# A change to a kernel

A Trainium2 kernel in Tile for eight cores. Each change is traced through the code before it is run; then its result is given, and at the end why.

## The inputs

From the reference program:

~~~python
kernel_name = 'mk_macaron_d1_jaxref_r4_713f3a'
~~~

The reference program's inputs, by name, type and shape, before any split over the cores:

~~~text
L0_attn_x: bfloat16 [8, 512, 256]
L0_attn_Wqkv: bfloat16 [4, 768, 256]
L0_attn_bqkv: bfloat16 [4, 768]
L0_attn_Wo: bfloat16 [4, 256, 256]
L0_attn_bo: bfloat16 [4, 256]
L0_ffn_Wc: bfloat16 [256, 32, 4]
L0_ffn_bc: bfloat16 [32, 4]
L0_ffn_W1: bfloat16 [32, 4, 256, 32]
L0_ffn_b1: bfloat16 [32, 4, 32]
L0_ffn_W2: bfloat16 [32, 4, 256, 32]
L0_ffn_b2: bfloat16 [32, 4, 256]
~~~

## The kernel

This version passes the check below. Lines that stand in the diff are not repeated here, as marked.

~~~python
from concourse import mybir
from concourse.masks import make_identity
from concourse.libnrt import PhysicalAddress, logical_to_physical_core_id
from concourse.replica_groups import get_dma_mask_from_physical
CH = ("core_a", "core_b", "hbm")
BF = mybir.dt.bfloat16
F32 = mybir.dt.float32
ALU = mybir.AluOpType
ACTF = mybir.ActivationFunctionType
AX = mybir.AxisListType
ENG = mybir.EngineType
def input_shard_spec():
    return {
        "L0_attn_x": (CH, None, None),
        "L0_ffn_W1": (CH, None, None, None),
        "L0_ffn_W2": (CH, None, None, None),
        "L0_attn_Wqkv": (("core_a", "core_b"), "hbm", None),
        "L0_attn_Wo": (("core_a", "core_b"), "hbm", None),
    }
def kernel(tc, ins, outs):
    nc = tc.nc
    x = ins["L0_attn_x"]
    out = outs[0]
    with (
        tc.sbuf_pool(name="per", bufs=1) as per,
        tc.sbuf_pool(name="wk", bufs=2) as wk,
        tc.psum_pool(name="ps", bufs=1) as ps,
    ):
        turn = {"A": 0, "B": 0}
        ring = {"A": ("S", "T"), "B": ("Q", "C", "K", "C")}
        nbuf = {"S": 2, "T": 2, "C": 2, "Q": 1, "K": 1}
        def bank(tag, dt=F32, shape=None):
            shape = shape or ([128, 512] if dt == F32 else [128, 1024])
            if tag in turn:
                r = ring[tag]
                t = r[turn[tag] % len(r)]
                turn[tag] += 1
# ... lines 38 to 43 stand in the diff
        nc.scalar.dma_start(out=xb[:], in_=x[0].rearrange("(k p) d -> p k d", p=128))
        wc = per.tile([128, 2, 128], BF, name="wc")
        nc.sync.dma_start(out=wc[:], in_=ins["L0_ffn_Wc"][:, :, :].rearrange("(h p) e s -> p h (e s)", p=128))
        w2s = per.tile([128, 16, 64], BF, name="w2s")
        nc.sync.dma_start(out=w2s[:], in_=ins["L0_ffn_W2"][:, :, :, :].rearrange("e s (p h) f -> p (e s) (h f)", h=2))
        tieL = per.tile([3, 128], BF, name="tieL")
# ... lines 50 to 59 stand in the diff
        ident = per.tile([128, 128], BF, name="ident")
        warm = per.tile([1, 1], F32, name="warm")
        nc.vector.memset(warm[:], 0.0)
        nc.scalar.activation(warm[:], warm[:], ACTF.Exp)
        mhalf = per.tile([128, 1], F32, name="mhalf")
        nc.vector.memset(mhalf[:], -0.5)
        pmat = per.tile([128, 4, 128], BF, name="pmat")
        nc.vector.memset(pmat[:], 0.0)
        tieF = per.tile([3, 32], F32, name="tieF")
        tieV = per.tile([3, 32], F32, name="tieV")
        tieH = per.tile([3, 32], BF, name="tieH")
        tieR = per.tile([3, 32], BF, name="tieR")
        masks = per.tile([128, 2], F32, name="masks")
        auxm = per.tile([128, 2], F32, name="auxm")
# ... lines 74 to 80 stand in the diff
        x1 = per.tile([128, 4, 256], F32, name="x1")
        x2 = per.tile([128, 4, 256], F32, name="x2")
        xaT = per.tile([128, 2, 4, 128], BF, name="xaT")
# ... lines 84 to 139 stand in the diff
                    for h in range(2):
                        nc.tensor.transpose(pt[:, (e * 2 + h) * 128:(e * 2 + h + 1) * 128],
                                            w2r[:, e, h].rearrange("p s f -> p (s f)"), ident[:])
                nc.scalar.copy(w2m[:].rearrange("q e (p h) -> q e h p", h=2),
                               pt[:].rearrange("q (e h p) -> q e h p", e=4, h=2))
                incs.append(send(1, W2, w2m[:].rearrange("p a b -> p (a b)")))
                wam = per.tile([128, 4, 2, 128], BF, name="wam")
                pt = bank("A", BF)
                for c in range(4):
# ... lines 149 to 211 stand in the diff
                        nc.tensor.matmul(gb[k][j][:, h, :], xn[32 * j:32 * j + 32, k, h::2],
                                         perm[32 * j:32 * j + 32, k, :], start=True, stop=True)
# ... lines 214 to 257 stand in the diff
                        nc.tensor.matmul(rb[:, e8 * 64:(e8 + 1) * 64], W2v[:, e, 128 * h:128 * h + 128],
# ... lines 259 to 269 stand in the diff
                    for j in range(4):
                        nc.tensor.transpose(tb[:, (h * 4 + j) * 128:(h * 4 + j + 1) * 128], rpT[h][:, 4 * k + j, :], ident[:])
                rp[k] = wk.tile([128, 2, 4, 128], BF, name="rp", tag="rp", bufs=4)
# ... lines 273 to 307 stand in the diff
            kb = bank("K")
            for g in (2, 3, 0, 1):
                R_, c = 2 * i + g // 3, g % 3
                for h in range(2):
                    o = qb[:, g, :] if g < 2 else kb[:, (g - 2) * 128:(g - 1) * 128]
                    nc.tensor.matmul(o, WAv[:, R_, c, h, :], xaT[:, h, i, :], start=(h == 0), stop=(h == 1))
            qkb[i] = (qb, kb)
        def kq_out(i):
            qb, kb = qkb[i]
            q0 = wk.tile([128, 2, 2, 128], BF, name="q0", tag="q0", bufs=3)
            kx = wk.tile([128, 2, 2, 128], BF, name="kx", tag="kx", bufs=4)
            for u in range(2):
                nc.scalar.activation(kx[:, u].rearrange("p b t -> p (b t)"), kb[:, 0:256], ACTF.Identity,
                                     bias=auxm[:, u:u + 1], scale=masks[:, u:u + 1])
                nc.vector.scalar_tensor_tensor(q0[:, u], qb[:], masks[:, u:u + 1],
                                               bqm[:, u, :, i:i + 1].to_broadcast([128, 2, 128]), ALU.mult, ALU.add)
# ... lines 324 to 346 stand in the diff
                nc.vector.tensor_reduce(mpads[i][:, :, 32 * r + 16:32 * r + 16 + 129:128].rearrange("p u b -> p b u"),
                                        s1[i, w][r2][:].rearrange("p (b u k) -> p b u k", b=2, u=2), AX.X, ALU.max, negate=True)
        def shift(i):
            mts[i] = bank("C", BF, [128, 512])
            for u in range(2):
                for b in range(2):
                    nc.tensor.transpose(mts[i][:, (u * 2 + b) * 128:(u * 2 + b + 1) * 128],
                                        mpads[i][:, u, 16 * u + b * 128:16 * u + b * 128 + 128], ident[:])
        def shift_out(i):
# ... lines 356 to 370 stand in the diff
                    for u in range(2):
                        sl = (b * 2 + u) * 128
                        hd = 8 * b + 2 * r + u
                        nc.tensor.matmul(obs[i][:, hd, :], pTs[i, r][:, sl:sl + 128], vps[i][:, hd, :], start=True, stop=True)
        def weigh_out(i):
            ob = obs[i]
            rc = wk.tile([128, 16], F32, name="rc", tag="rc")
            nc.vector.reciprocal(rc[:], ob[:, :, 16])
            o = wk.tile([128, 16, 16], BF, name="o", tag="o")
            nc.vector.tensor_tensor(o[:], ob[:, :, 0:16], rc[:].unsqueeze(2).to_broadcast([128, 16, 16]), ALU.mult)
            os_[i] = o
        def turn_o(i):
            ot = bank("C", BF, [128, 256])
            for h in range(2):
                nc.tensor.transpose(ot[:, h * 128:(h + 1) * 128], os_[i][:, 8 * h:8 * h + 8, :].rearrange("p a b -> p (a b)"), ident[:])
            oT = wk.tile([128, 2, 128], BF, name="oT", tag="oT")
            nc.scalar.copy(oT[:].rearrange("p h m -> p (h m)"), ot[:])
            oTs[i] = oT
        def project(i):
            ybs[i] = bank("C", shape=[128, 256])
            for h in range(2):
                nc.tensor.matmul(ybs[i][:].rearrange("p (c e) -> p c e", c=2), oTs[i][:, h, :], WAv[:, 2 * i:2 * i + 2, 3, h, :],
                                 start=(h == 0), stop=(h == 1))
        def project_out(i):
            nc.scalar.copy(Y[:, i, :], ybs[i][:])
# ... lines 396 to 427 stand in the diff
                nc.tensor.matmul(ub[k][:], pmat[r, i, :], Y[r, i, :], start=False, stop=(i == 3))
        def residual(k):
# ... lines 430 to 436 stand in the diff
                    rank = arm.logical % 8
                    phys = [logical_to_physical_core_id(arm.logical - rank + r, arm.node_id_4) for r in range(8)]
                    mask = [get_dma_mask_from_physical(p, phys[0]) for p in phys]
                    if rank:
                        pa = PhysicalAddress.from_phys(phys[0])
                        cc.remote_dma(ys[j][:, rank, :], ym[j][:], remote_sem=cc.sems[j], pid=pa.pnc, routing_id=pa.rid,
                                      dma_engine_mask=mask[rank])
                    else:
                        cc.wait_inc(cc.sems[j], sum(m.bit_count() for m in mask[1:]), acquire=[ys[j][:]])
            with tc.If(pid == 0):
# ... lines 447 to 449 stand in the diff
~~~

## The check

Each version is built for the chip and then run in the instruction-level simulator with its race detector on. The run must end, and the outputs must be finite and agree with the reference within bounds. A version can fail by a data race, a semaphore race, a deadlock, NaN or inf, wrong values, a read of memory that it has not written, or a refusal by the build. The simulator fills memory that was never written with NaN and refuses most reads of bytes that still belong to an earlier tile. Tile gives a tile its slot at its first write; tiles of one tag take their slots in the order in which the code first writes them, while other ready work may be reordered; a deadlock over slots is found when the kernel is built.

## Change 1, to the kernel above

~~~diff
--- before.py
+++ after.py
@@ -38,6 +38,8 @@
                 tag = t
             return ps.tile(shape, dt, name="bk" + tag, tag=tag, bufs=nbuf[tag])
         pid = nc.sync.partition_id()
+        order = tc.manual_schedule(engines={ENG.PE, ENG.DVE, ENG.Activation, ENG.Pool})
+        order.__enter__()
         w1s = per.tile([128, 16, 64], BF, name="w1s")
         nc.sync.dma_start(out=w1s[:], in_=ins["L0_ffn_W1"][:, :, :, :].rearrange("e s (p h) f -> p (e s) (h f)", h=2))
         xb = per.tile([128, 4, 256], BF, name="xb")
@@ -50,10 +52,16 @@
         nc.vector.memset(tieL[:], 1.0)
         nc.sync.dma_start(out=tieL[0:1, :], in_=ins["L0_ffn_bc"][:, :].rearrange("e s -> (e s)").unsqueeze(0))
         was = per.tile([128, 4, 256], BF, name="was")
+        nc.sync.dma_start(out=was[:, 0:3, :], in_=ins["L0_attn_Wqkv"][0].rearrange("(c p) d -> p c d", p=128))
+        nc.scalar.dma_start(out=was[:, 3, :], in_=ins["L0_attn_Wo"][0])
         b1 = per.tile([32, 128], BF, name="b1")
+        nc.sync.dma_start(out=b1[:], in_=ins["L0_ffn_b1"][:, :, :].rearrange("e s f -> e (s f)"))
         b2 = per.tile([128, 256], BF, name="b2")
+        nc.sync.dma_start(out=b2[:], in_=ins["L0_ffn_b2"][:, :, :].rearrange("e s d -> (e s) d"))
         bqkv = per.tile([4, 768], BF, name="bqkv")
+        nc.scalar.dma_start(out=bqkv[:], in_=ins["L0_attn_bqkv"][:, :])
         bo = per.tile([128, 256], BF, name="bo")
+        nc.scalar.dma_start(out=bo[:], in_=ins["L0_attn_bo"][:, :].unsqueeze(0).to_broadcast([32, 4, 256]))
         W1 = per.tile([128, 8, 1024], BF, name="W1")
         W2 = per.tile([128, 8, 1024], BF, name="W2")
         WA = per.tile([128, 8, 1024], BF, name="WA")
@@ -74,7 +82,8 @@
         ablk = per.tile([128, 32, 4, 16], BF, name="ablk")
         dmask = per.tile([128, 64], BF, name="dmask")
         sel = per.tile([128, 32, 4], BF, name="sel")
-        onesel = per.tile([4, 4, 128], BF, name="onesel")
+        bvD = per.tile([128, 2, 4, 128], BF, name="bvD")
+        bop = per.tile([128, 256], BF, name="bop")
         bqm = per.tile([128, 2, 2, 4], F32, name="bqm")
         mpads = [per.tile([128, 2, 272], BF, name=f"mpad{j}") for j in range(4)]
         vps = [per.tile([128, 16, 17], BF, name=f"vp{j}") for j in range(4)]
@@ -84,56 +93,75 @@
         Y = per.tile([128, 4, 256], BF, name="Y")
         ym = [per.tile([128, 256], BF, name=f"ym{j}") for j in range(4)]
         ys = [per.tile([128, 8, 256], BF, name=f"ys{j}") for j in range(4)]
-        def layernorm(src, xn, k, on_act=False):
+        lns = {}
+        def ln_stats(src, k):
             st = wk.tile([128, 6], F32, name="st", tag="st", bufs=4)
             nc.vector.bn_stats(st[:], src[:, k, :])
-            mv = wk.tile([128, 2], F32, name="mv", tag="mv", bufs=4)
+            mv = wk.tile([128, 2], F32, name="mv", tag="mv", bufs=5)
             nc.vector.bn_aggr(mv[:], st[:])
             ve = wk.tile([128, 1], F32, name="ve", tag="ve", bufs=4)
             nc.vector.tensor_scalar(ve[:], mv[:, 1:2], 1e-5, None, ALU.add)
-            rs = wk.tile([128, 1], F32, name="rs", tag="rs", bufs=4)
+            rs = wk.tile([128, 1], F32, name="rs", tag="rs", bufs=5)
             nc.gpsimd.tensor_tensor(rs[:], ve[:], mhalf[:], ALU.pow)
-            if on_act:
-                nb = wk.tile([128, 1], F32, name="nb", tag="nb", bufs=4)
-                nc.vector.scalar_tensor_tensor(nb[:], mv[:, 0:1], -1.0, rs[:], ALU.mult, ALU.mult)
-                nc.scalar.activation(xn[:, k, :], src[:, k, :], ACTF.Identity, bias=nb[:], scale=rs[:])
-            else:
-                nc.vector.tensor_scalar(xn[:, k, :], src[:, k, :], mv[:, 0:1], rs[:], ALU.subtract, ALU.mult)
+            lns[k] = (mv, rs)
+        def ln_dve(src, xn, k):
+            mv, rs = lns[k]
+            nc.vector.tensor_scalar(xn[:, k, :], src[:, k, :], mv[:, 0:1], rs[:], ALU.subtract, ALU.mult)
+        def ln_act(src, xn, k):
+            mv, rs = lns[k]
+            nb = wk.tile([128, 1], F32, name="nb", tag="nb", bufs=4)
+            nc.vector.scalar_tensor_tensor(nb[:], mv[:, 0:1], -1.0, rs[:], ALU.mult, ALU.mult)
+            nc.scalar.activation(xn[:, k, :], src[:, k, :], ACTF.Identity, bias=nb[:], scale=rs[:])
         def transposed(xn, k):
             pt = bank("B", BF, [128, 2, 128])
             for h in range(2):
                 nc.tensor.transpose(pt[:, h, :], xn[:, k, h * 128:(h + 1) * 128], ident[:])
             return pt
         xn1 = wk.tile([128, 4, 256], BF, name="xn", tag="xn")
-        with tc.manual_schedule(engines={ENG.Pool}):
-            make_identity(nc, ident[:])
-            nc.gpsimd.iota(tieF[:], pattern=[[1, 32]], base=0, channel_multiplier=0, allow_small_or_imprecise_dtypes=True)
-            for k in range(4):
-                v = pmat[32 * k:32 * k + 32]
-                nc.gpsimd.affine_select(out=v, in_=v, compare_op=ALU.not_equal, fill=1.0, base=0,
-                                        pattern=[[-1, 4], [1, 128]], channel_multiplier=-4)
-            w1m = per.tile([128, 4, 2, 4, 32], BF, name="w1m")
-            nc.vector.tensor_copy(w1m[:].rearrange("p e h s f -> p e s h f"),
-                                  w1s[:].rearrange("p (e s) (h f) -> p e s h f", s=4, h=2))
+        make_identity(nc, ident[:])
+        nc.gpsimd.iota(tieF[:], pattern=[[1, 32]], base=0, channel_multiplier=0, allow_small_or_imprecise_dtypes=True)
+        for k in range(4):
+            v = pmat[32 * k:32 * k + 32]
+            nc.gpsimd.affine_select(out=v, in_=v, compare_op=ALU.not_equal, fill=1.0, base=0,
+                                    pattern=[[-1, 4], [1, 128]], channel_multiplier=-4)
+        nc.vector.memset(dmask[:], 0.0)
+        for s in range(4):
+            nc.vector.memset(dmask[32 * s:32 * s + 32, 16 * s:16 * s + 16], 1.0)
+        nc.vector.tensor_scalar(tieV[:], tieF[:], 1e-6 / 31.0, None, ALU.mult)
+        nc.vector.tensor_copy(tieH[:], tieV[:])
+        nc.vector.tensor_sub(tieR[:], tieV[:], tieH[:])
+        nc.vector.tensor_copy(tieR[0:2, :], tieH[0:2, :])
+        nc.vector.memset(tieR[0:1, :], 1.0)
+        idv = ident[:].rearrange("p (r q c) -> p q r c", r=4, q=2)
+        for q in range(2):
+            nc.vector.tensor_reduce(masks[:, q:q + 1], idv[:, q], AX.XY, ALU.add)
+            nc.vector.tensor_reduce(auxm[:, q:q + 1], idv[:, 1 - q, :, 0:1], AX.XY, ALU.add)
+        for k in range(4):
+            s = slice(32 * k, 32 * k + 32)
+            nc.vector.tensor_copy(sel[s], ident[s, 32 * k:32 * k + 4].unsqueeze(1).to_broadcast([32, 32, 4]))
+        nc.vector.memset(ablk[:], 0.0)
+        w1m = per.tile([128, 4, 2, 4, 32], BF, name="w1m")
+        nc.vector.tensor_copy(w1m[:].rearrange("p e h s f -> p e s h f"),
+                              w1s[:].rearrange("p (e s) (h f) -> p e s h f", s=4, h=2))
+        W1v = W1[:].rearrange("p r (e h q) -> p (r e) h q", e=4, h=2)
+        W2v = W2[:].rearrange("p r (e d) -> p (r e) d", e=4)
+        WAv = WA[:].rearrange("p r (c h q) -> p r c h q", c=4, h=2)
+        def startup_tail():
             with tc.collective(replica_groups=[list(range(8))], shared_outs=[W1[:], W2[:], WA[:]], sems=3) as cc:
                 def send(j, dst, src):
                     return cc.remote_dma_broadcast_einops(dst[:], src, remote_sem=cc.sems[j], repeat="R p f -> S p R f")
                 incs = [send(0, W1, w1m[:].rearrange("p a b c d -> p (a b c d)"))]
-                late = [(was[:, 0:3, :], ins["L0_attn_Wqkv"][0].rearrange("(c p) d -> p c d", p=128), was[0:1, 0, 0:1]),
-                        (was[:, 3, :], ins["L0_attn_Wo"][0], was[0:1, 3, 0:1]),
-                        (b1[:], ins["L0_ffn_b1"][:, :, :].rearrange("e s f -> e (s f)"), b1[0:1, 0:1]),
-                        (b2[:], ins["L0_ffn_b2"][:, :, :].rearrange("e s d -> (e s) d"), b2[0:1, 0:1]),
-                        (bqkv[:], ins["L0_attn_bqkv"][:, :], bqkv[0:1, 0:1]),
-                        (bo[:], ins["L0_attn_bo"][:, :].unsqueeze(0).to_broadcast([32, 4, 256]), bo[0:1, 0:1])]
-                for d, i, t in late:
-                    nc.vector.tensor_copy(t, w1m[0:1, 0, 0, 0, 0:1])
-                for d, i, t in late:
-                    nc.sync.dma_start(out=d, in_=i)
-                for k in range(4):
-                    layernorm(xb, xn1, k)
+                ln_stats(xb, 0)
+                ln_stats(xb, 1)
+                ln_dve(xb, xn1, 0)
+                ln_stats(xb, 2)
+                ln_dve(xb, xn1, 1)
+                ln_stats(xb, 3)
+                ln_dve(xb, xn1, 2)
                 w2r = per.tile([128, 4, 2, 4, 32], BF, name="w2r")
                 nc.vector.tensor_copy(w2r[:].rearrange("p e h s f -> p e s h f"),
                                       w2s[:].rearrange("p (e s) (h f) -> p e s h f", s=4, h=2))
+                ln_dve(xb, xn1, 3)
                 w2m = per.tile([128, 4, 256], BF, name="w2m")
                 pt = bank("A", BF)
                 for e in range(4):
@@ -149,63 +177,49 @@
                     for h in range(2):
                         nc.tensor.transpose(pt[:, (c * 2 + h) * 128:(c * 2 + h + 1) * 128],
                                             was[:, c, h * 128:(h + 1) * 128], ident[:])
-                nc.scalar.copy(wam[:].rearrange("q c h p -> q (c h p)"), pt[:])
+                nc.vector.tensor_copy(wam[:].rearrange("q c h p -> q (c h p)"), pt[:])
+                nc.gpsimd.memset(bvD[:], 0.0)
                 incs.append(send(2, WA, wam[:].rearrange("p a b c -> p (a b c)")))
                 for d, inc, sem in zip((W1, W2, WA), incs, cc.sems):
                     cc.wait_inc(sem, inc, acquire=[d[:]])
             for j in range(4):
                 nc.gpsimd.memset(mpads[j][:], 0.0)
                 nc.gpsimd.memset(vps[j][:], 1.0)
-        W1v = W1[:].rearrange("p r (e h q) -> p (r e) h q", e=4, h=2)
-        W2v = W2[:].rearrange("p r (e d) -> p (r e) d", e=4)
-        WAv = WA[:].rearrange("p r (c h q) -> p r c h q", c=4, h=2)
-        nc.vector.tensor_scalar(tieV[:], tieF[:], 1e-6 / 31.0, None, ALU.mult)
-        nc.vector.tensor_copy(tieH[:], tieV[:])
-        nc.vector.tensor_sub(tieR[:], tieV[:], tieH[:])
-        nc.vector.tensor_copy(tieR[0:2, :], tieH[0:2, :])
-        nc.vector.memset(tieR[0:1, :], 1.0)
-        nc.vector.memset(dmask[:], 0.0)
-        for s in range(4):
-            nc.vector.memset(dmask[32 * s:32 * s + 32, 16 * s:16 * s + 16], 1.0)
-        nc.vector.memset(ablk[:], 0.0)
-        idv = ident[:].rearrange("p (r q c) -> p q r c", r=4, q=2)
-        for q in range(2):
-            nc.vector.tensor_reduce(masks[:, q:q + 1], idv[:, q], AX.XY, ALU.add)
-            nc.vector.tensor_reduce(auxm[:, q:q + 1], idv[:, 1 - q, :, 0:1], AX.XY, ALU.add)
-        for k in range(4):
-            s = slice(32 * k, 32 * k + 32)
-            nc.vector.tensor_copy(sel[s], ident[s, 32 * k:32 * k + 4].unsqueeze(1).to_broadcast([32, 32, 4]))
-        nc.vector.tensor_copy(onesel[:], ident[0:4, 0:4].unsqueeze(2).to_broadcast([4, 4, 128]))
-        def ffn(src, dst, xn=None, pre=None, post=None):
-            normed = xn is not None
-            if not normed:
-                xn = wk.tile([128, 4, 256], BF, name="xn", tag="xn")
+            pb = bank("A", BF, [128, 4, 4])
+            for j, g in enumerate((0, 1, 4, 5)):
+                nc.tensor.transpose(pb[:, j, :], bqkv[0:4, g * 128:(g + 1) * 128], ident[0:4, 0:4])
+            for u in range(2):
+                nc.vector.tensor_scalar(bqm[:, u], pb[:, 0:2, :], masks[:, u:u + 1], None, ALU.mult)
+            for i in range(4):
+                nc.vector.tensor_copy(bvD[:, :, i, i::32], pb[:, 2:4, i:i + 1].to_broadcast([128, 2, 4]))
+        startup_tail()
+        def ffn(src, dst, xn, pre=None, post=None):
+            normed = pre is None
             permT = wk.tile([128, 512], BF, name="permT", tag="permT")
             perm = wk.tile([128, 4, 128], BF, name="perm", tag="perm")
             G = wk.tile([128, 2, 128, 16], BF, name="G", tag="G", bufs=1)
-            wb, gb = {}, {}
-            def route(k):
-                if not normed:
-                    pre(k)
-                    layernorm(src, xn, k)
+            wb, gb, xnT, ib = {}, {}, {}, {}
+            def turn(k):
                 wb[k] = bank("B")
                 pt = wb[k][:, 0:128].bitcast(BF)
                 for h in range(2):
                     nc.tensor.transpose(pt[:, h * 128:(h + 1) * 128], xn[:, k, h * 128:(h + 1) * 128], ident[:])
-                xnT = wk.tile([128, 2, 128], BF, name="xnT", tag="xnT", bufs=4)
-                nc.scalar.copy(xnT[:].rearrange("p h t -> p (h t)"), pt)
+                xnT[k] = wk.tile([128, 2, 128], BF, name="xnT", tag="xnT", bufs=4)
+                nc.scalar.copy(xnT[k][:].rearrange("p h t -> p (h t)"), pt)
+            def logits(k):
                 lg = wb[k][:, 128:256].rearrange("p (n t) -> p n t", t=32)
                 nc.tensor.matmul(lg, tieL[:], tieR[:].unsqueeze(1).to_broadcast([3, 4, 32]), start=True, stop=False)
                 for h in range(2):
-                    nc.tensor.matmul(lg, wc[:, h, :], xnT[:, h, :], start=False, stop=(h == 1))
+                    nc.tensor.matmul(lg, wc[:, h, :], xnT[k][:, h, :], start=False, stop=(h == 1))
                 mx = wk.tile([128, 4], F32, name="mx", tag="mx", bufs=4)
                 nc.vector.tensor_reduce(mx[:], lg, AX.X, ALU.max)
                 nc.vector.tensor_tensor(permT[:, 128 * k:128 * k + 128].rearrange("p (n t) -> p n t", t=32), lg,
                                         mx[:].unsqueeze(2).to_broadcast([128, 4, 32]), ALU.is_equal)
-            def gather(k):
+            def choose(k):
                 pp = wb[k][:, 256:320].bitcast(BF)
                 nc.tensor.transpose(pp, permT[:, k * 128:(k + 1) * 128], ident[:])
                 nc.scalar.copy(perm[:, k, :], pp)
+            def gather(k):
                 gb[k] = [bank("A", shape=[128, 2, 128]) for _ in range(4)]
                 for h in range(2):
                     for j in range(4):
@@ -214,44 +228,72 @@
             def spread(k):
                 for j in range(4):
                     o = G[:, :, :, 4 * k + j]
-                    if (normed and j % 2) or (not normed and (k < 3 or j % 2)):
+                    if j % 2:
                         nc.scalar.copy(o, gb[k][j][:])
                     else:
                         nc.vector.tensor_copy(o, gb[k][j][:])
-            route(0)
-            route(1)
+            def bias(eb):
+                ib[eb] = bank("B")
+                nc.tensor.matmul(ib[eb][:], b1[:], ident[0:32, 8 * eb:8 * eb + 8].unsqueeze(2).to_broadcast([32, 8, 64]),
+                                 start=True, stop=False)
+            def pre_a(k):
+                if not normed:
+                    pre(k)
+                    ln_stats(src, k)
+            def pre_b(k):
+                if not normed:
+                    ln_act(src, xn, k)
+            pre_a(0)
+            pre_a(1)
+            pre_b(0)
+            turn(0)
+            pre_a(2)
+            pre_b(1)
+            turn(1)
+            pre_a(3)
+            logits(0)
+            pre_b(2)
+            turn(2)
+            choose(0)
+            logits(1)
+            pre_b(3)
+            turn(3)
             gather(0)
-            route(2)
+            choose(1)
+            bias(0)
+            logits(2)
             spread(0)
             gather(1)
-            route(3)
+            choose(2)
+            bias(1)
+            logits(3)
             spread(1)
             gather(2)
+            choose(3)
+            bias(2)
             spread(2)
             gather(3)
+            bias(3)
             spread(3)
             for eb in range(4):
-                ib = bank("B")
-                nc.tensor.matmul(ib[:], b1[:], ident[0:32, 8 * eb:8 * eb + 8].unsqueeze(2).to_broadcast([32, 8, 64]),
-                                 start=True, stop=False)
                 for e8 in range(8):
                     e = eb * 8 + e8
                     for h in range(2):
-                        nc.tensor.matmul(ib[:, e8 * 64:(e8 + 1) * 64], W1v[:, e, h, :],
+                        nc.tensor.matmul(ib[eb][:, e8 * 64:(e8 + 1) * 64], W1v[:, e, h, :],
                                          G[:, h, 4 * e:4 * e + 4, :].rearrange("p s n -> p (s n)"),
                                          start=False, stop=(h == 1 and e8 == 7))
                 if eb % 2:
-                    iv = ib[:].rearrange("p (e s n) -> p e s n", e=8, s=4)
+                    iv = ib[eb][:].rearrange("p (e s n) -> p e s n", e=8, s=4)
                     for s in range(4):
                         nc.scalar.activation(ablk[32 * s:32 * s + 32, eb * 8:eb * 8 + 8, s, :],
                                              iv[32 * s:32 * s + 32, :, s, :], ACTF.Relu)
                 else:
                     nc.vector.scalar_tensor_tensor(ablk[:, eb * 8:eb * 8 + 8].rearrange("p e s n -> p e (s n)"),
-                                                   ib[:].rearrange("p (e q) -> p e q", e=8), 0.0,
+                                                   ib[eb][:].rearrange("p (e q) -> p e q", e=8), 0.0,
                                                    dmask[:].unsqueeze(1).to_broadcast([128, 8, 64]), ALU.max, ALU.mult)
             rpT = [wk.tile([128, 16, 128], BF, name=f"rpT{h}", tag=f"rpT{h}", bufs=1) for h in range(2)]
-            for h in range(2):
-                for eb in range(4):
+            for eb in range(4):
+                for h in range(2):
                     rb = bank("A" if h == 0 else "B")
                     for e8 in range(8):
                         e = eb * 8 + e8
@@ -259,11 +301,11 @@
                                          ablk[:, e].rearrange("p s n -> p (s n)"), start=True, stop=True)
                     o = rpT[h][:, :, eb * 32:eb * 32 + 32].rearrange("p n e -> p e n")
                     i = rb[:].rearrange("p (e n) -> p e n", n=16)
-                    if eb % 2 or (h == 1 and eb == 2):
+                    if h:
                         nc.scalar.copy(o, i)
                     else:
                         nc.vector.tensor_copy(o, i)
-            rp = {}
+            rp, sb = {}, {}
             def back(k):
                 tb = bank("A", BF)
                 for h in range(2):
@@ -273,35 +315,53 @@
                 cp = nc.scalar.copy if k % 2 else nc.vector.tensor_copy
                 cp(rp[k][:].rearrange("p h j d -> p (h j d)"), tb[:])
             def scatter(k):
-                sb = bank("B", shape=[128, 256])
-                nc.tensor.matmul(sb[:], permT[:, 128 * k:128 * k + 128], b2[:], start=True, stop=False)
+                sb[k] = bank("B", shape=[128, 256])
+                nc.tensor.matmul(sb[k][:], permT[:, 128 * k:128 * k + 128], b2[:], start=True, stop=False)
                 for h in range(2):
                     for j in range(4):
                         n = 4 * k + j
-                        nc.tensor.matmul(sb[32 * j:32 * j + 32, 128 * h:128 * h + 128], permT[:, 32 * n:32 * n + 32],
+                        nc.tensor.matmul(sb[k][32 * j:32 * j + 32, 128 * h:128 * h + 128], permT[:, 32 * n:32 * n + 32],
                                          rp[k][:, h, j, :], start=False, stop=(h == 1))
-                nc.vector.scalar_tensor_tensor(dst(k), sb[:], 0.5, src[:, k, :], ALU.mult, ALU.add)
-            for t in range(6):
-                if t < 4:
-                    back(t)
-                if 0 <= t - 1 < 4:
-                    scatter(t - 1)
-                if t >= 2 and post:
-                    post(t - 2)
+            def add(k):
+                nc.vector.scalar_tensor_tensor(dst(k), sb[k][:], 0.5, src[:, k, :], ALU.mult, ALU.add)
+                if post:
+                    post(k, 0)
+            back(0)
+            back(1)
+            scatter(0)
+            back(2)
+            add(0)
+            scatter(1)
+            back(3)
+            add(1)
+            scatter(2)
+            add(2)
+            scatter(3)
+            add(3)
+            if post:
+                for k in range(4):
+                    post(k, 1)
         xna = wk.tile([128, 4, 256], BF, name="xn", tag="xn")
-        def before_attention(k):
-            layernorm(x1, xna, k, on_act=True)
+        def before_attention(k, part):
+            if part == 0:
+                ln_stats(x1, k)
+                if k:
+                    ln_act(x1, xna, k - 1)
+                if k == 3:
+                    ln_act(x1, xna, 3)
+                return
             pt = transposed(xna, k)
             for h in range(2):
                 o = xaT[:, h, :, 32 * k:32 * k + 32].rearrange("p i m -> p m i")
                 i = pt[:, h, :].rearrange("p (m i) -> p m i", i=4)
                 nc.scalar.copy(o, i)
         ffn(xb, lambda k: x1[:, k, :], xn1, post=before_attention)
-        pb = bank("A", BF, [128, 2, 4])
-        for g in range(2):
-            nc.tensor.transpose(pb[:, g, :], bqkv[0:4, g * 128:(g + 1) * 128], ident[0:4, 0:4])
-        for u in range(2):
-            nc.vector.tensor_scalar(bqm[:, u], pb[:], masks[:, u:u + 1], None, ALU.mult)
+        pbo = bank("A", shape=[128, 256])
+        for i in range(4):
+            for h in range(2):
+                nc.tensor.matmul(pbo[:].rearrange("p (c e) -> p c e", c=2), bvD[:, h, i, :], WAv[:, 2 * i:2 * i + 2, 3, h, :],
+                                 start=(i == 0 and h == 0), stop=(i == 3 and h == 1))
+        nc.vector.tensor_tensor(bop[:], pbo[:], bo[:], ALU.add)
         qkb, q0s, kxs, q2s, pTs, obs, s1, s2, mts, os_, oTs, ybs = ({} for _ in range(12))
         def kq(i):
             qb = bank("Q", shape=[128, 2, 128])
@@ -324,23 +384,25 @@
             q0s[i], kxs[i] = q0, kx
         def val(i):
             vb = qkb[i][1][:, 256:512]
-            nc.tensor.matmul(vb, onesel[:, i, :], bqkv[:, 512:768], start=True, stop=False)
             for h in range(2):
                 nc.tensor.matmul(vb.rearrange("p (c e) -> p c e", c=2), xaT[:, h, i, :], WAv[:, 2 * i + 1, 1:3, h, :],
-                                 start=False, stop=(h == 1))
+                                 start=(h == 0), stop=(h == 1))
         def val_out(i):
             nc.scalar.copy(vps[i][:, :, 0:16], qkb[i][1][:, 256:512].rearrange("p (h e) -> p h e", e=16))
-        def scores(tag, w, lhs, rhs):
-            sb = [bank(tag) for _ in range(2)]
+        def scores(f, w, g, v):
+            jobs = []
+            if 0 <= f < 4:
+                s1[f, w] = [bank("S") for _ in range(2)]
+                jobs += [(s1[f, w][r], 2 * w + r, q0s[f], kxs[f]) for r in range(2)]
+            if 0 <= g < 4:
+                s2[g, v] = [bank("T") for _ in range(2)]
+                jobs += [(s2[g, v][r], 2 * v + r, kxs[g], q2s[g]) for r in range(2)]
             for b in range(2):
                 for u in range(2):
                     sl = (b * 2 + u) * 128
-                    for r in range(2):
-                        p = 32 * (2 * w + r)
-                        nc.tensor.matmul(sb[r][:, sl:sl + 128], lhs[p:p + 32, u, b, :], rhs[p:p + 32, u, b, :], start=True, stop=True)
-            return sb
-        def first(i, w):
-            s1[i, w] = scores("S", w, q0s[i], kxs[i])
+                    for sb, r, lhs, rhs in jobs:
+                        p = slice(32 * r, 32 * r + 32)
+                        nc.tensor.matmul(sb[:, sl:sl + 128], lhs[p, u, b, :], rhs[p, u, b, :], start=True, stop=True)
         def first_out(i, w):
             for r2 in range(2):
                 r = 2 * w + r2
@@ -356,15 +418,13 @@
             q2 = wk.tile([128, 2, 2, 128], BF, name="q2", tag="q2")
             nc.vector.tensor_tensor(q2[:].rearrange("p u b t -> p (u b t)"), mts[i][:], q0s[i][:].rearrange("p u b t -> p (u b t)"), ALU.add)
             q2s[i] = q2
-        def second(i, w):
-            s2[i, w] = scores("T", w, kxs[i], q2s[i])
         def second_out(i, w):
             for r2 in range(2):
                 pT = wk.tile([128, 512], BF, name="pT", tag="pT", bufs=6)
                 nc.scalar.activation(pT[:], s2[i, w][r2][:], ACTF.Exp, scale=0.25)
                 pTs[i, 2 * w + r2] = pT
         def weigh(i, w):
-            if w == 0:
+            if i not in obs:
                 obs[i] = bank("C", shape=[128, 16, 17])
             for r in (2 * w, 2 * w + 1):
                 for b in range(2):
@@ -396,32 +456,37 @@
         def at(f, i, *a):
             if 0 <= i < 4:
                 f(i, *a)
-        with tc.manual_schedule(engines={ENG.PE, ENG.DVE, ENG.Activation}):
-            for c in range(-2, 5):
-                at(kq, c + 2)
-                at(second_out, c, 0)
-                at(first_out, c + 1, 0)
-                at(kq_out, c + 2)
-                at(project_out, c - 1)
-                at(second, c, 1)
-                at(first, c + 1, 1)
-                at(weigh, c, 0)
-                at(first_out, c + 1, 1)
-                at(second_out, c, 1)
-                at(val, c + 2)
-                at(val_out, c + 2)
-                at(weigh, c, 1)
-                at(shift, c + 1)
-                at(weigh_out, c)
-                at(shift_out, c + 1)
-                at(first, c + 2, 0)
-                at(turn_o, c)
-                at(second, c + 1, 0)
-                at(project, c)
+        at(kq, 0)
+        at(kq_out, 0)
+        at(kq, 1)
+        for c in range(-2, 4):
+            scores(c + 2, 0, c, 1)
+            at(first_out, c + 2, 0)
+            at(second_out, c, 1)
+            if c == -2:
+                at(val, 0)
+                at(val_out, 0)
+            at(kq_out, c + 3)
+            at(project, c - 1)
+            at(project_out, c - 1)
+            scores(c + 2, 1, c, 0)
+            at(kq, c + 4)
+            at(first_out, c + 2, 1)
+            at(second_out, c, 0)
+            at(weigh, c, 1)
+            at(val, c + 3)
+            at(val_out, c + 3)
+            at(weigh, c, 0)
+            at(shift, c + 2)
+            at(shift_out, c + 2)
+            at(weigh_out, c)
+            at(turn_o, c)
+        project(3)
+        project_out(3)
         ub = [bank("A", shape=[128, 256]) for _ in range(4)]
         for k in range(4):
             r = slice(32 * k, 32 * k + 32)
-            nc.tensor.matmul(ub[k][:], sel[r].rearrange("p a b -> p (a b)"), bo[r], start=True, stop=False)
+            nc.tensor.matmul(ub[k][:], sel[r].rearrange("p a b -> p (a b)"), bop[r], start=True, stop=False)
         for i in range(4):
             for k in range(4):
                 r = slice(32 * k, 32 * k + 32)
@@ -430,7 +495,8 @@
             nc.vector.scalar_tensor_tensor(x2[:, k, :], ub[k][:], 0.25, x1[:, k, :], ALU.mult, ALU.add)
         ov = out[:, :, :].rearrange("r (k p) d -> p r k d", p=128)
         with tc.collective(replica_groups=[list(range(8))], shared_outs=[t[:] for t in ys], sems=4) as cc:
-            ffn(x2, lambda k: ym[k][:], pre=residual)
+            xn2 = wk.tile([128, 4, 256], BF, name="xn", tag="xn")
+            ffn(x2, lambda k: ym[k][:], xn2, pre=residual)
             cc.wait_entry_barrier(synchronizes=[t[:] for t in ys])
             for j in range(4):
                 for arm in tc.SwitchCoreId([ENG.Pool], n=128):
@@ -447,3 +513,4 @@
                 for j in range(4):
                     nc.sync.dma_start(out=ov[:, 0, j, :], in_=ym[j][:])
                     nc.sync.dma_start(out=ov[:, 1:8, j, :], in_=ys[j][:, 1:8, :])
+        order.__exit__(None, None, None)
~~~

### Trace

1. Hunks, in order.
 - A manual schedule over PE, DVE, Activation and Pool is entered before the first loads and left at the very end.
 - Loads of `was`, `b1`, `b2`, `bqkv`, `bo` move forward; the `late` copies go.
 - `onesel` goes; `bvD` and `bop` arrive.
 - `layernorm` splits into `ln_stats`, `ln_dve`, `ln_act`; `mv` and `rs` get 5 slots.
 - Constant set-up moves before the collective; `startup_tail` adds `pb` (bank A) and fills `bqm`, `bvD`.
 - `ffn` is cut into `turn`, `logits`, `choose`, `gather`, `spread`, `bias`, `add`, on A and B banks.
 - `pbo` (bank A) makes `bop`, which replaces `bo` in the `ub` matmuls.
 - `val` loses its bias matmul; `scores` interleaves S and T; the attention loop is reordered over tags Q, K, C, S, T.
 - `xn2` is passed to the second `ffn`.

2. Early loads. Are the bytes read before a writer exists? `was[:, 0:3, :]` and `was[:, 3, :]` are loaded whole before the transposes of `was`; `b1`, `b2`, `bqkv`, `bo` likewise, each on sync or scalar queues. The removed one-element copies only delayed the DMAs. Closed by the DMA lines themselves.

3. Constants. `masks` reads `ident` after `make_identity`; `tieV` reads `tieF` after the iota; `pmat` is memset before `affine_select`. All writers precede in program order, and the Tile dependencies cover the cross-engine parts.

4. Pool order: identity, iota, selects, `send(0)`, four `pow`, `send(1)`, `bvD` memset, `send(2)`, the waits, then the `mpads` and `vps` memsets. Could a `pow` be stuck behind the waits while something needed for a send needs it? The startup `ln_stats` calls come before `send(1)`, and `w2m` needs DVE, PE and ACT work which the earlier `pow`s allow. No cycle.

5. `bvD` values. `bvD[:, :, i, i::32]` fills columns i, i+32, i+64, i+96 with `pb[:, 2:4, i]`, that is the two halves of V bias row i (g = 4, 5 give columns 512 to 767). As the stationary operand it gives `pbo` row 32k+i the product of that bias and the `WAv[:, 2 * i:2 * i + 2, 3, h, :]` used by `project`. `sel[32k+i]` then selects row i for token 4a+i, the row pattern that `bo` already has. Softmax weights are normalised by column 16 of ones, so moving the V bias past the weights keeps the sum. `bop` is written on all 128 rows. Values close.

6. First `ffn` banks. A counter: w2 transposes 0 (S), `wam` 1 (T), `pb` 2 (S), `gather(0)` 3 to 6 (T,S,T,S), each with earlier readers already emitted. B counter: `turn(0..3)` take Q, C, K, C. `bias(0)` takes Q; is `wb[0]` finished? `choose(0)` stands before it. `bias(1)` takes C after `choose(1)`, `bias(2)` takes K after `choose(2)`, `bias(3)` takes C after `choose(3)`. `gather(1)` follows `spread(0)`. No PE write here precedes the release it needs.

7. The rest of `ffn`: the `rb` tiles take B 8 to 11 after the `ablk` reads, `scatter(k)` takes B 12 to 15, and `transposed` takes 16 to 19 after the `add`s. `lns[k]` is overwritten only after its reader: `post(k, 0)` runs `ln_act` for k−1, and for 3 at the end. These close.

8. Attention prologue. The order is `at(kq, 0)`, `at(kq_out, 0)`, `at(kq, 1)`, and only then the loop. Which slots? `bank("K")` is not in `turn`, so the tag stays K, and `nbuf` has `"Q": 1, "K": 1`. `kq(0)` first writes `kb0` in the only K slot. `kq_out(0)` reads `kb[:, 0:256]` and `qb[:]`. For Q that is the last use, so `qb1` can take its slot.

9. Is `kb0` also finished when `kq(1)` writes? `val(i)` writes `vb = qkb[i][1][:, 256:512]`, the upper half of the same K tile, and `val_out(i)` reads it by `nc.scalar.copy(vps[i][:, :, 0:16], qkb[i][1][:, 256:512]...)`. `at(val, 0)` and `at(val_out, 0)` stand in the first loop trip, under `if c == -2`, after `scores(0, 0, -2, 1)`. So `kb0` has accessors still to come after `kq(1)`.

10. Now the order on PE. `kq` runs `for g in (2, 3, 0, 1)`, so the first matmul of `kq(1)` is to `kb1`, its first write. It needs the one K slot, which frees only when all accessors of `kb0` are done, `val(0)` and `val_out(0)` included. `val(0)` is a PE matmul emitted after `kq(1)`. The manual schedule holds PE to the written order, so `val(0)` cannot pass `kq(1)`, and `kq(1)` cannot start before `val(0)`. Could another engine free the slot? No: the missing accessor is on PE itself.

11. Does the same shape recur? At c = −2 the body has `at(kq, c + 4)`, i.e. `kq(2)`, before `at(val, c + 3)`, i.e. `val(1)`. At c = −1 it is `kq(3)` before `val(2)`. At c = 0 `kq(4)` is skipped. So three PE cycles are written, not one. The removed loop ran `kq(c + 2)` and then `val(c + 2)` in one trip, so each K tile was drained before the next `kq`.

12. Could K have a second bank? The buffers add up to 2+2+2+1+1 = 8 tiles of one 2 KiB bank each, the whole PSUM as the Trainium skill gives it (8 banks per partition), and the diff leaves `nbuf` alone. So no spare slot exists.

13. Remaining places, briefly. C tiles: `obs`, `mts`, the `turn_o` and `project` tiles are each drained before the second following C tile is written. `q0` has 3 slots, `kx` 4, `pT` 6, enough for the distances in the loop. `scores` writes separate banks for S and T. The `ub` tiles are read by all four `pre_a` calls before `gather(0)` in the second `ffn`. How the builder treats the `tc.If` and `SwitchCoreId` inside the longer manual schedule is not shown by the printed lines.

14. Weighing. The bias algebra, the `ffn` banks and the early loads hold. The K-slot cycle is certain on every schedule, because the PE order is fixed, and a slot deadlock is found when the kernel is built, before any value is computed. The forecast is a deadlock at `kq(1)`, with `kb1` waiting for `kb0`, whose remaining accessors `val(0)` and `val_out(0)` come later.

Verdict before the run: it deadlocks (chance of passing: 5 in 100).

### Result

The version deadlocked.

~~~text
concourse.bass_interp.DeadlockException: Deadlock detected!
Tile bkK_763 (needed by I-764, InstMatmult from kernel.py::373) is waiting for a slot of tag 'K' of pool 'ps' (bufs=1); all of that tag's slots are held by bkK_747.
If the tiles on a line above must be live at the same time, raise bufs= for their tag or give some of them another tag.
Core 0, ins I-765, InstMatmult from kernel.py::373 deadlocked waiting for instruction I-764, InstMatmult from kernel.py::373 to start in instruction I-765
Core 0, ins I-766, InstMatmult from kernel.py::373 deadlocked waiting for instruction I-765, InstMatmult from kernel.py::373 to start in instruction I-766
Core 0, ins I-774, InstMatmult from kernel.py::405 deadlocked waiting for instruction I-771, InstMatmult from kernels/tile_own_f
~~~

## Trying a fix

Steps 8 to 11 already found this fault: bkK_763, first written by I-764, is `kb1`, and bkK_747, holding tag 'K' (bufs=1), is `kb0`. The repair is to put each `val` and `val_out` before the next `kq`, in the prologue and in the loop's `at(kq, c + 4)`.

~~~diff
--- before.py
+++ after.py
@@ -459,4 +459,6 @@
         at(kq, 0)
         at(kq_out, 0)
+        at(val, 0)
+        at(val_out, 0)
         at(kq, 1)
         for c in range(-2, 4):
@@ -464,12 +466,8 @@
             at(first_out, c + 2, 0)
             at(second_out, c, 1)
-            if c == -2:
-                at(val, 0)
-                at(val_out, 0)
             at(kq_out, c + 3)
             at(project, c - 1)
             at(project_out, c - 1)
             scores(c + 2, 1, c, 0)
-            at(kq, c + 4)
             at(first_out, c + 2, 1)
             at(second_out, c, 0)
@@ -477,4 +475,5 @@
             at(val, c + 3)
             at(val_out, c + 3)
+            at(kq, c + 4)
             at(weigh, c, 0)
             at(shift, c + 2)
~~~

Every `kb` now has its last reader, `val_out`, before the next first write of tag K, and `kq_out` has already emptied Q. No tile is added, so the eight banks still suffice, and `q0`, `kx`, `q2` and the C tiles keep their distances. The deadlock could have hidden a later fault, in the long manual schedule around the second collective or in values. The recount of both finds none, so a pass is likely. Chance of passing: 83 in 100.

The patched version passed the check.

The run confirms that moving `val` and `val_out` before the next `kq`, in the prologue and in the loop, cures the fault; no run tested either move alone, and the patched version was not run on a chip. It gives up `kq(c + 4)` directly behind `scores(c + 2, 1, c, 0)` and `kq(1)` ahead of `val(0)`. The rest of the change stays, and the printed code shows no further place to mend.

## Why change 1 failed

A tile takes its slot at its first write, and a tag with one slot gives it on only after every accessor of the earlier tile, whichever part of the tile it uses. That a slot is taken at the first write is given with the check, and the message names the slot of tag 'K' as held by the earlier tile. Before the change, `kq(c + 2)`, `kq_out(c + 2)`, `val(c + 2)` and `val_out(c + 2)` stood in that order in one trip, so each K tile was drained before the next `kq`.

On a chip. The build stops while the instructions are being ordered, so no program exists and nothing reaches a chip.

The trace in hindsight. The forecast was right, by the true cause. Steps 9 and 10 decided it: the upper half of the K tile has accessors still to come on PE. Step 11's count of three holds: `kq(1)`, `kq(2)` and `kq(3)`; the message shows only the first, and the other two were mended in the patched version without having been run as faults. Step 12's sum of 8 banks holds.

Step 4 is false where it lists "the waits" among Pool's instructions: `cc.wait_inc` is called without `block_collective`, so it executes nothing and holds no engine. Its conclusion of no cycle there is unaffected. Step 7 is inexact where it says that the `rb` tiles take B 8 to 11: by `bank("A" if h == 0 else "B")` only the four tiles of h = 1 do, and the four of h = 0 are on A. This does not touch the forecast.

Step 13 leaves open how `tc.If` and `SwitchCoreId` are handled inside the longer schedule. The patched version keeps those lines and passes, so that doubt closes for the simulator.

To carry over. When a manual schedule reorders stages that share a tag with n slots, list every accessor of each tile, including those that use another part of it. Check that at the first write of a later tile fewer than n earlier tiles have an accessor that stands behind it in an engine's fixed order, or waits for an instruction that does; with one slot that means none.
